# A change to a kernel

A Trainium2 kernel in raw Bass. Each change is traced through the code before it is run; then its result is given, and at the end why.

## The inputs

From the reference program:

~~~python
kernel_name = 'mk_decoder_preln_d1_seqx_r4_d7d0c3'
~~~

The reference program's inputs, by name, type and shape:

~~~text
x: float32 [16, 256, 256]
ctx_1024: float32 [16, 256, 256]
L0_attn_Wq: float32 [256, 256]
L0_attn_Wk: float32 [256, 256]
L0_attn_Wv: float32 [256, 256]
L0_attn_Wo: float32 [256, 256]
L0_attn_omega: float32 [128, 64]
L0_attn_W1: float32 [256, 1024]
L0_attn_b1: float32 [1024]
L0_attn_W2: float32 [1024, 256]
L0_attn_b2: float32 [256]
L0_attn_gamma: float32 [256]
L0_attn_beta: float32 [256]
L0_xattn_edge_index: int32 [2, 16]
L0_xattn_Wq: float32 [256, 256]
L0_xattn_bq: float32 [256]
L0_xattn_Wk: float32 [256, 256]
L0_xattn_bk: float32 [256]
L0_xattn_Wv: float32 [256, 256]
L0_xattn_bv: float32 [256]
L0_ffn_Wg: float32 [16, 256]
L0_ffn_W1: float32 [16, 256, 176]
L0_ffn_W2: float32 [16, 176, 256]
L0_ffn_W3: float32 [16, 256, 176]
~~~

## The kernel

This version passes the check below. Parts that the changes do not touch are left out, as marked.

~~~python
from contextlib import ExitStack
import concourse.bass as bass
from concourse import mybir
F32 = mybir.dt.float32
F32R = mybir.dt.float32r
I32 = mybir.dt.int32
BF16 = mybir.dt.bfloat16
ALU = mybir.AluOpType
ACT = mybir.ActivationFunctionType
AX_X = mybir.AxisListType.X
P = 128
LN_EPS = 1e-5
ATTN_LN_EPS = 1e6
FEAT_EPS = 1e-6
def decoder(nc, x, ctxT, WqT, WkT, Wv, Wo, omegaT, W1, b1, W2, b2, gamma, beta,
            xWqT, xbq, xWkT, xbk, xWvT, xbv, WgT, E1, E3, E2, out):
    NSEQ, S, D = x.shape
# ... lines 18 to 23 left out
    FC = FF // P
# ... lines 25 to 32 left out
    PHI_SCALE = float(M) ** -0.5
# ... lines 34 to 60 left out
    with ExitStack() as stack:
# ... lines 62 to 66 left out
        b1_sb = sb("b1_sb", [P, FC])
# ... lines 68 to 77 left out
        before = sb("before", [P, P])
# ... lines 79 to 149 left out
        fT = cut(pair("fT", FC * S), "p (f s) -> p f s", f=FC)
# ... lines 151 to 172 left out
        relu = relu_v1[:, 0:4 * S].rearrange("p (a b s) -> p a b s", a=2, b=2)
# ... lines 174 to 209 left out
        ps = stack.enter_context(nc.psum_tensor("ps", [P, 8, 512], F32))
# ... lines 211 to 242 left out
        w1_ps, relu_ready, fT_ready = sem("w1_ps"), sem("relu_ready"), sem("fT_ready")
# ... lines 244 to 324 left out
        def _(sp):
# ... lines 326 to 339 left out
            load(b1_sb[:, :], b1, ffn_loaded)
# ... lines 341 to 384 left out
            def turn(i, a, f, b, r, nxt):
                last_ffn = isinstance(i, int) and i == NSEQ
# ... lines 387 to 451 left out
        def _(pool):
# ... lines 453 to 483 left out
            def root(n, seq, eps):
                pool.wait_ge(mv_ready[n], seq + 1)
                pool.tensor_tensor(veps[:, n, :], mv[:, n, :, 1], eps[:, :], ALU.add).then_inc(veps_ready[n], 1)
                pool.wait_ge(veps_ready[n], seq + 1)
                pool.tensor_tensor(rstd[:, n, :], veps[:, n, :], halfneg[:, :], ALU.pow).then_inc(rstd_ready[n], 1)
            def add_bias(seq, row, after, done):
                hold(pool, after, seq + 1)
                xs = X[:, tiles_of(seq), :]
                pool.tensor_tensor(xs, xs, row[:, :].unsqueeze(1).broadcast_to([P, TS, D]), ALU.add).then_inc(done, 1)
            def split_ctx(seq):
# ... lines 494 to 496 left out
                pool.tensor_tensor(ctx[1], ctx_raw, ctx[0].bitcast(F32), ALU.subtract).then_inc(ctx_ready, 1)
# ... lines 498 to 503 left out
            def place_rows(r):
                step = [0]
                def then(ins):
                    step[0] += 1
                    ins.then_inc(ranked, 1)
                    pool.wait_ge(ranked, r * RANK_STEPS + step[0])
                pool.wait_ge(counts_ready, r + 1)
                then(pool.tensor_tensor(carry[:, 1, :], carry[:, 0, :], counts[:, TS, :], ALU.add))
                then(pool.tensor_tensor(upto[:, :, :], carry[:, :, :], counts[:, 0:TS, :], ALU.add))
                then(pool.tensor_tensor(carry[:, 0, :], carry[:, 1, :], counts[:, TS + 1, :], ALU.add))
# ... lines 514 to 518 left out
                while n > 1:
                    n //= 2
                    then(pool.tensor_tensor(sums[:, :, :, 0:n], sums[:, :, :, 0:n], sums[:, :, :, n:2 * n], ALU.add))
# ... lines 522 to 545 left out
            def turn(i, a, f, b, r, nxt):
# ... lines 547 to 552 left out
                if first(i):
                    for c in range(2):
                        half = slice(c * FC // 2, (c + 1) * FC // 2)
                        pool.wait_ge(split_hi, N_ATTN_SPLIT + 2 + (c + 1))
                        pool.tensor_tensor(w2[1][:, half, :], raw_w2[:, half, :], w2[0][:, half, :].bitcast(F32),
                                           ALU.subtract).then_inc(pool_split_lo, 1)
                    pool.wait_ge(split_hi, N_ATTN_SPLIT + 5)
                    pool.tensor_tensor(xwv[1], raw_xv[:, :, :], xwv[0].bitcast(F32), ALU.subtract)\
# ... lines 561 to 569 left out
                last_ffn = isinstance(i, int) and i == NSEQ
                last_cross = isinstance(i, int) and i == NSEQ + 1
                last_turn = isinstance(i, int) and i == NSEQ + 2
                if b is not None and not last_cross:
                    add_bias(b, bv_sb, xn2_ready, xbv_ready)
                    if last_ffn:
# ... lines 576 to 584 left out
                if r is not None and not last_ffn and not buffer_of(r):
# ... lines 586 to 590 left out
                if b is not None and not last_ffn:
                    root(3, b, eps_ln)
                if r is not None and not last_ffn:
# ... lines 594 to 596 left out
                if last_ffn:
# ... lines 598 to 600 left out
                if last_ffn:
# ... lines 602 to 606 left out
            def load_experts_up():
# ... lines 608 to 612 left out
                pool.wait_ge(w1_ps, NSEQ * 4)
# ... lines 614 to 632 left out
            def scatter(s, u):
# ... lines 634 to 636 left out
                pool.indirect_dma_start(out_rows, bass.IndirectOffsetOnAxis(sidx[:, u:u + 1], 0), yg[:, u, :], None,
                                        bounds_check=NT * P - 1, oob_is_err=False, compute_op=ALU.add).then_inc(scattered[u], 16)
            in_groups(lambda s, u, last: scatter(s, u), pool)
        @block.tensor
        def _(pe):
# ... lines 642 to 720 left out
            def turn(i, a, f, b, r, nxt):
                last_ffn = isinstance(i, int) and i == NSEQ
# ... lines 723 to 728 left out
                def ffn_in(g, bank):
# ... lines 730 to 733 left out
                    last.then_inc(w1_ps, 1)
# ... lines 735 to 740 left out
                if b is not None:
                    pe.wait_ge(ctx_ready, b + 1)
                    if not last_ffn:
# ... lines 744 to 749 left out
                    if last_ffn:
# ... lines 751 to 755 left out
                if last_ffn:
# ... lines 757 to 774 left out
                if b is not None:
                    if not last_ffn:
# ... lines 777 to 798 left out
                if a is not None:
                    if f is not None:
                        pe.wait_ge(relu_ready, f * 4 + 2)
# ... lines 802 to 807 left out
                if r is not None and not last_ffn and not last_cross:
                    count_choices()
                if last_ffn:
                    by_token(6, ctx, xwv).then_inc(v2_ps, 1)
                def ffn_out(t, lo, hi):
                    for ff in range(lo, hi):
                        last = mm3(ps[:, 4, t * D:(t + 1) * D], fT, w2, cols(ff, t * P, P), cols(ff, 0, D),
                                   ff == 0, ff == FC - 1)
                    return last
                if f is not None:
                    pe.wait_ge(fT_ready, f * 4 + 2)
# ... lines 819 to 824 left out
                if f is not None:
                    pe.wait_ge(fT_ready, f * 4 + 4)
                    ffn_out(0, FC // 2, FC)
                if last_ffn:
# ... lines 829 to 841 left out
                if f is not None and not last_ffn:
# ... lines 843 to 857 left out
                if f is not None and not last_ffn:
# ... lines 859 to 871 left out
                if f is not None and not last_ffn:
# ... lines 873 to 875 left out
                if b is not None and not last_ffn:
# ... lines 877 to 889 left out
                if f is not None and not last_ffn:
                    ffn_out(1, FC - 2, FC).then_inc(w2_ps, 1)
                if b is not None and not last_ffn:
# ... lines 893 to 961 left out
            up(0, 0)
            def slot_tiles(s, u, last):
                if isinstance(s, int) and s == 1:
                    pe.wait_ge(edges_loaded, 16 * 2)
                    for o in range(2):
                        last_mm = mm(ps[0:1, 1, (2 + o) * P:(3 + o) * P], edge[:, o, D:D + 1], ident[:, :])
                    last_mm.then_inc(edge_ps, 1)
                if isinstance(s, int) and s == 3:
                    pe.wait_ge(edges_read, 1)
                if not (last and u + 2 >= LEFT):
                    turn_rows(s + 2, (u + 2) % GB)
                if not (last and u + 1 >= LEFT):
                    up(s + 1, (u + 1) % GB)
                if isinstance(s, int) and s == 1:
                    pe.wait_ge(e2_loaded, 16 * 3)
                if not first(s):
                    down(s - 1, (u - 1) % GB)
                turn_hidden(s, u)
            in_groups(slot_tiles, pe, expert_at.clear)
            down(TILES - 1, LEFT - 1)
        @block.scalar
        def _(act):
            def copy(out_, in_):
                return act.activation(out_, in_, ACT.Copy)
            def bank(n):
                return ps[:, n, :].rearrange("p (a b) -> p a b", a=2)
            def copy_next(a):
                act.wait_ge(xnT_ps, a + 1)
                copy(xnT[0], bank(5)).then_inc(xnT_hi, 1)
            def split_fused(n, w):
                for c in range(DC):
                    act.wait_ge(fused_ps, 2 * n + c + 1)
                    act.mul(w[0][:, c, :], ps[:, 2 * n + c, :], PROJ_SCALE).then_inc(split_hi, 1)
            act.wait_ge(const_ready, N_CONST)
            act.wait_ge(attn_loaded, 16 * 2)
            for w, raw in ((wv, raw_v), (wo, raw_o)):
                copy(w[0], raw[:, :, :]).then_inc(split_hi, 1)
            split_fused(0, wq)
            copy_next(0)
            split_fused(1, wk)
            act.wait_ge(ffn_loaded, 16 * 6)
            for c in range(DC):
                act.activation(w1[0][:, c, :], raw_w1[:, c, :], ACT.Copy, scale=gam_sb[:, c:c + 1])\
                    .then_inc(split_hi, 1)
            for c in range(2):
                half = slice(c * FC // 2, (c + 1) * FC // 2)
                copy(w2[0][:, half, :], raw_w2[:, half, :]).then_inc(split_hi, 1)
            def copy_router_rows(b, bank_no):
                act.wait_ge(xn3T_ps, b + 1)
                copy(xn3T, bank(bank_no)).then_inc(xn3T_ready, 1)
            def turn(i, a, f, b, r, nxt):
                last_ffn = isinstance(i, int) and i == NSEQ
                last_cross = isinstance(i, int) and i == NSEQ + 1
                last_turn = isinstance(i, int) and i == NSEQ + 2
                if a is not None:
                    act.wait_ge(v_ps, a + 1)
                    copy(v1[:, :, :, 0:DH], ps[:, 5, :].rearrange("p (t h d) -> p t h d", t=TS, h=H))\
                        .then_inc(v1_ready, 1)
                def round_part(p):
                    hold(act, part_loaded, (i + 1) * (4 * 16))
                    for hi, raw in zip(split_hi_of(p), split_raw(p)):
                        copy(hi, raw).then_inc(part_hi_ready, 1)
                i_first_split = isinstance(i, int) and i == FIRST_SPLIT
                if splits_of(i) and not i_first_split:
                    round_part(*splits_of(i))
                def own_rows(kept):
                    for j in range(TOPK):
                        last = copy(kept[:, :, j, 0:D], xn3)
                    last.then_inc(rows_kept, 1)
                def features(g):
                    act.wait_ge(nmax_ready, a * 4 + (g + 1))
                    for h in range(H):
                        last = act.activation(phi[:, g, h, :], ps[:, g, h * M:(h + 1) * M], ACT.Exp,
                                              bias=nmax[:, g, h:h + 1])
                    last.then_inc(phi_ready, 1)
                def hidden(g, bank_no):
                    act.wait_ge(w1_ps, f * 4 + (g + 1))
                    if g >= 2:
                        act.wait_ge(fT_ready, f * 4 + (g - 1))
                    elif not first(f):
# ... lines 1042 to 1049 stand in the diff
                    copy(v2[0], bank(bank_no)).then_inc(v2_hi, 1)
                if b is not None:
                    act.wait_ge(xn2T_ps, b + 1)
                    copy(xn2T[0], bank(6)).then_inc(xn2T_hi, 1)
                if b is not None:
                    if not last_ffn:
                        values(b, 7)
                if last_cross:
                    copy_router_rows(b - 1, 0)
                if f is not None:
                    act.wait_ge(zT_ps, f + 1)
                    copy(hT[0], bank(4)).then_inc(hT_hi, 1)
                if a is not None:
                    features(0)
                if b is not None:
                    act.wait_ge(q_ps, b + 1)
                    for c in range(DC):
                        last = act.activation(qT[0][:, c, :], bank(6)[:, c, :], ACT.Identity, bias=bg_sb[:, c:c + 1])
                    last.then_inc(qT_hi, 1)
                if last_cross:
                    own_rows(rows_cross)
                if a is not None:
                    features(1)
                if first(i):
                    act.wait_ge(cross_loaded, 16 * 7)
                    copy(xwv[0], raw_xv[:, :, :]).then_inc(split_hi, 1)
                if f is not None:
                    if first(f):
                        act.wait_ge(split_lo, N_DVE_SPLIT)
                        act.wait_ge(pool_split_lo, N_POOL_SPLIT)
                        act.wait_ge(b1_ready, 1)
                    hidden(0, 2)
                    hidden(1, 3)
                if b is not None:
                    act.wait_ge(snmax_ready, b + 1)
                    for t in range(TS):
                        last = act.activation(pr[:, t, :], bank(7)[:, t, :], ACT.Exp, bias=snmax[:, t:t + 1],
                                              accum_out=ssum[:, t:t + 1])
                    last.then_inc(pr_ready, 1)
                def choice_counts(seq):
                    act.wait_ge(gap_ready, seq + 1)
                    act.activation(egap[:, :], gap[:, :], ACT.Exp).then_inc(egap_ready, 1)
                    if last_cross or last_turn:
                        return
                    if not first(seq):
                        act.wait_ge(hot_used, seq)
                    act.wait_ge(rank_ps, seq + 1)
                    copy(counts[:, :, :].rearrange("p n e -> p (n e)"), ps[:, 5, 0:2 * TS * NE])\
                        .then_inc(counts_ready, 1)
                if last_ffn:
                    hidden(2, 0)
                    hidden(3, 1)
                    values(b, 6)
                else:
                    if f is not None:
                        hidden(2, 0)
                    if f is not None:
                        hidden(3, 1)
                if a is not None:
                    features(2)
                if a is not None:
                    features(3)
                if i_first_split:
                    round_part(splits_of(i)[0])
                if r is not None and not last_ffn and not last_cross and not last_turn:
                    choice_counts(r)
                if b is not None:
                    act.wait_ge(prT_ps, b + 1)
                    copy(prT[0], bank(7)).then_inc(prT_hi, 1)
                if last_ffn or last_cross:
                    choice_counts(r)
                if a is not None:
                    for n in range(2):
                        act.wait_ge(qpT_ps, a * 2 + (n + 1))
                        last = act.activation(qpT[:, 2 * n:2 * n + 2, :], bank(n), ACT.Identity,
                                              bias=feat_eps[:, 0:1], scale=PHI_SCALE)
                    last.then_inc(qpT_ready, 1)
                if i_first_split:
                    round_part(*splits_of(i)[1:])
                if b is not None and not last_ffn:
                    if last_cross:
                        act.wait_ge(logit_ps, b)
                    copy_router_rows(b, 7)
                if a is not None:
                    act.wait_ge(attnT_ps, a + 1)
                    copy(attnT[0], bank(2)).then_inc(attnT_hi, 1)
                if nxt is not None:
                    copy_next(nxt)
                if first(i):
                    for n, nat in enumerate((nat_q, nat_k)):
                        act.wait_ge(cross_w_ps, n + 1)
                        copy(nat, bank(6 + n)).then_inc(cross_w_ready, 1)
                    act.wait_ge(cross_w_ps, 3)
                    act.mul(xwq[0], bank(6), SCORE_SCALE).then_inc(split_hi, 1)
                if last_turn:
                    own_rows(rows_last)
                    choice_counts(r)
            in_turns(act, turn)
            act.activation(silu_first[:, :], feat_eps[:, :], ACT.Silu)
            act.wait_ge(plan_ready, 1)
            def rows_hi(s, u):
                act.wait_ge(xgT_ps, s + 1)
                copy(xgT[0][:, u % 2], ps[:, u % 2, 0:D].rearrange("p (c s) -> p c s", c=DC)).then_inc(xgT_hi, 1)
            def tile_of(s):
                return nc.values_load_multi_w_load_instructions(
                    tile_i[0:1, bass.ds(s, 1)], engines=[mybir.EngineType.Activation], min_val=0, max_val=ROW_TILES - 1,
                    skip_runtime_bounds_check_because="VectorE limits the tile numbers to 0..ROW_TILES-1")[1][0]
            def load_rows(s, u, tile):
                hold(act, sidx_ready, s - (GB - 1))
                hold(act, yg_ready, s - (GB - 1))
                act.dma_start(xg[:, u, :], row_tiles[:, bass.ds(tile, 1), :].rearrange("p t w -> p (t w)"))\
                    .then_inc(rows_loaded[u], 16)
            def gate_half(s, u):
                if not (isinstance(s, int) and s < 2):
                    act.wait_ge(hid_ready, s - 1)
                act.wait_ge(e13_ps, s + 1)
                act.activation(silu[:, u % 2, :], ps[:, 2 + u % 2, 0:INTER], ACT.Silu).then_inc(silu_ready, 1)
            def hidden_hi(s, u):
                if not (isinstance(s, int) and s < 2):
                    act.wait_ge(e2_ps, s - 1)
                act.wait_ge(hidT_ps, s + 1)
                copy(hidT[0][:, u % 2], ps[:, 4 + u % 2, 0:2 * P].rearrange("p (c s) -> p c s", c=2))\
                    .then_inc(hidT_hi, 1)
            def rows_out(s, u):
                if not (isinstance(s, int) and s < GB):
                    act.wait_ge(scattered[u], (s - u) * PER + 16)
                act.wait_ge(e2_ps, s + 1)
                act.activation(yg[:, u, :], ps[:, 6 + u % 2, 0:D], ACT.Copy, scale=xg[:, u, D + 1:D + 2])\
                    .then_inc(yg_ready, 1)
            rows_hi(0, 0)
            rows_hi(1, 1)
            gate_half(0, 0)
            def slot_tiles(s, u, last):
                if not (last and u + 2 >= LEFT):
                    rows_hi(s + 2, (u + 2) % GB)
# ... lines 1185 to 1198 left out
        def _(dve):
            def bank(n):
                return ps[:, n, :].rearrange("p (a b) -> p a b", a=2)
# ... lines 1202 to 1211 left out
            def ln_apply(n, seq, src, dst, done):
                dve.wait_ge(mv_ready[n], seq + 1)
                dve.wait_ge(rstd_ready[n], seq + 1)
                for t in range(TS):
                    last = dve.tensor_scalar(dst[:, t, :], src(t), mv[:, n, t, 0:1], rstd[:, n, t:t + 1],
                                             ALU.subtract, ALU.mult)
                last.then_inc(done, 1)
            def rest(dst, whole, hi, waits, value, done):
                dve.wait_ge(waits, value)
                dve.tensor_tensor(dst, whole, hi.bitcast(F32), ALU.subtract).then_inc(done, 1)
            def rest_biased(dst, whole, bias, hi, waits, value, done):
                dve.wait_ge(waits, value)
                for c in range(DC):
                    last = dve.scalar_tensor_tensor(dst[:, c, :], whole[:, c, :], bias[:, c:c + 1],
                                                    hi[:, c, :].bitcast(F32), ALU.add, ALU.subtract)
# ... lines 1227 to 1233 left out
            def rest_fused(n, w):
                for c in range(DC):
                    dve.wait_ge(split_hi, 2 + 2 * n + c + 1)
                    dve.scalar_tensor_tensor(w[1][:, c, :], ps[:, 2 * n + c, :], PROJ_SCALE,
                                             w[0][:, c, :].bitcast(F32), ALU.mult, ALU.subtract).then_inc(split_lo, 1)
            for n, (w, raw) in enumerate(((wv, raw_v), (wo, raw_o))):
                rest(w[1], raw[:, :, :], w[0], split_hi, n + 1, split_lo)
            rest_fused(0, wq)
            rest_next(0)
            rest_fused(1, wk)
            for c in range(DC):
                dve.wait_ge(split_hi, N_ATTN_SPLIT + (c + 1))
                dve.scalar_tensor_tensor(w1[1][:, c, :], raw_w1[:, c, :], gam_sb[:, c:c + 1],
                                         w1[0][:, c, :].bitcast(F32), ALU.mult, ALU.subtract).then_inc(split_lo, 1)
            def part_rest(p, n):
                raw, hi = split_raw(p)[n], split_hi_of(p)[n]
                hold(dve, part_hi_ready, p[1] * 3 + (n + 1))
                dve.tensor_tensor(raw.bitcast(F32R), raw, hi.bitcast(F32), ALU.subtract).then_inc(part_lo_ready, 1)
            CHOICE_STEPS = 4 + 1 + 4
            def choose(r, j, scores):
                step = [j * 5]
                def then(ins):
                    step[0] += 1
                    ins.then_inc(chosen, 1)
                    dve.wait_ge(chosen, r * CHOICE_STEPS + step[0])
                then(dve.tensor_reduce(best[:, j, :], scores[:, :, :], AX_X, ALU.max))
                for t in range(TS):
                    last = dve.scalar_tensor_tensor(eq[:, t, :], scores[:, t, :], best[:, j, t:t + 1], back[:, t, :],
                                                    ALU.is_equal, ALU.mult)
                then(last)
                then(dve.tensor_reduce(pick[:, j, :], eq[:, :, :], AX_X, ALU.max))
                then(dve.tensor_tensor(hot[:, j], back[:, :, :], pick[:, j, :].unsqueeze(2).broadcast_to([P, TS, NE]),
                                       ALU.is_equal))
                if j == 0:
                    then(dve.scalar_tensor_tensor(masked[:, :, :], hot[:, 0], -3e38, scores[:, :, :],
                                                  ALU.mult, ALU.add))
            def gates(r):
                step = [r * 2]
                def then(ins):
                    step[0] += 1
                    ins.then_inc(gated, 1)
                    dve.wait_ge(gated, step[0])
                then(dve.tensor_scalar(gden[:, :], egap[:, :], 1.0, None, ALU.add))
                kept = (rows, rows_cross, rows_last)[buffer_of(r)]
                if not first(r) and not buffer_of(r):
                    hold(dve, placed, r * 16 * TOPK * TS)
                then(dve.reciprocal(kept[:, :, 0, D + 1], gden[:, :]))
                dve.tensor_tensor(kept[:, :, 1, D + 1], kept[:, :, 0, D + 1], egap[:, :], ALU.mult)\
                    .then_inc(gates_ready, 1)
            steps = [0]
            def then(ins):
                steps[0] += 1
                ins.then_inc(routed, 1)
                dve.wait_ge(routed, steps[0])
            def place_own(r):
                ranks = ps[:, 5, 0:2 * TS * NE].rearrange("p (n e) -> p n e", e=NE)
                dve.wait_ge(place_ready, r)
                dve.wait_ge(rank_ps, r + 1)
                then(dve.tensor_tensor(carry[:, 1, :], carry[:, 0, :], ranks[:, TS, :], ALU.add))
                then(dve.tensor_tensor(upto[:, :, :], carry[:, :, :], ranks[:, 0:TS, :], ALU.add))
                then(dve.tensor_tensor(sums[:, :, :, :], hot[:, :, :, :],
                                       upto[:, :, :].unsqueeze(1).broadcast_to([P, TOPK, TS, NE]), ALU.mult))
                then(dve.tensor_reduce(place_f[:, :, :], sums[:, :, :, :], AX_X, ALU.add))
                dve.tensor_copy(place_i[:, buffer_of(r), :, :], place_f[:, :, :]).then_inc(place_ready, 1)
                then(dve.tensor_tensor(carry[:, 0, :], carry[:, 1, :], ranks[:, TS + 1, :], ALU.add))
            def logits_in(b, bank_no):
                hold(dve, logit_ps, b + 1)
                dve.tensor_copy(logits[:, :, :], ps[:, bank_no, 0:TS * NE].rearrange("p (t e) -> p t e", e=NE))\
                    .then_inc(logit_ready, 1)
            def first_sum(f):
                dve.wait_ge(w2_ps, f + 1)
                dve.wait_ge(xb2_ready, f + 1)
                xs = X[:, tiles_of(f), :]
                dve.tensor_tensor(xs, bank(4), xs, ALU.add).then_inc(x1_ready, 1)
                hold(dve, x1_ready, f + 1)
                ln_stats(2, f, lambda t: x_tile(f, t))
            def turn(i, a, f, b, r, nxt):
                last_ffn = isinstance(i, int) and i == NSEQ
                last_cross = isinstance(i, int) and i == NSEQ + 1
                def row_max(g):
                    dve.wait_ge(proj_ps, a * 4 + (g + 1))
                    dve.tensor_reduce(nmax[:, g, :], ps[:, g, :].rearrange("p (h m) -> p h m", h=H), AX_X, ALU.max,
# ... lines 1316 to 1322 stand in the diff
                    ln_apply(1, f, lambda t: y[:, t, :], y, z_ready)
                if b is not None:
                    rest(xn2T[1], bank(6), xn2T[0], xn2T_hi, b + 1, xn2T_ready)
                if b is not None:
                    if not last_ffn:
                        rest(v2[1], bank(7), v2[0], v2_hi, b + 1, v2_ready)
                if f is not None:
                    rest(hT[1], bank(4), hT[0], hT_hi, f + 1, hT_ready)
                if a is not None:
                    row_max(1)
                if last_cross:
                    dve.wait_ge(xn2_ready, b + 1)
                    dve.tensor_tensor(X[:, tiles_of(b), :], X[:, tiles_of(b), :],
                                      bv_sb[:, :].unsqueeze(1).broadcast_to([P, TS, D]), ALU.add).then_inc(xbv_ready, 1)
                i_first_split = isinstance(i, int) and i == FIRST_SPLIT
                for p in splits_of(i):
                    if not i_first_split:
                        part_rest(p, 0)
                if b is not None:
                    rest_biased(qT[1], bank(6), bg_sb, qT[0], qT_hi, b + 1, qT_ready)
                def first_choice():
                    if not first(r):
                        dve.wait_ge(place_ready if buffer_of(r) == 2 else hot_used, r)
                    dve.wait_ge(logit_ready, r + 1)
                    choose(r, 0, logits)
                if r is not None and not last_cross:
                    first_choice()
                if f is not None:
                    hidden(0)
                if b is not None:
                    dve.wait_ge(xn2_ready, b + 1)
                    for t in range(TS):
                        last = dve.scalar_tensor_tensor(xrow_full[:, t, :], xn2[:, t, :], 1.0, wrow[:, :],
                                                        ALU.mult, ALU.mult, accum_out=xrow[:, t:t + 1])
                    last.then_inc(shifted, 1)
                    dve.wait_ge(shifted, b * 4 + 1)
                    dve.tensor_tensor(row_bias[:, :], xrow[:, :], brow_sb[:, :], ALU.add).then_inc(shifted, 1)
                    dve.wait_ge(shifted, b * 4 + 2)
                    dve.wait_ge(score_ps, b + 1)
                    dve.tensor_reduce(smax[:, :], bank(7), AX_X, ALU.max, negate=True).then_inc(shifted, 1)
                    dve.wait_ge(shifted, b * 4 + 3)
                    dve.tensor_tensor(row_max_of[:, :], smax[:, :], row_bias[:, :], ALU.subtract).then_inc(shifted, 1)
                    dve.wait_ge(shifted, b * 4 + 4)
                    dve.tensor_tensor(snmax[:, :], row_max_of[:, :], row_bias[:, :], ALU.add).then_inc(snmax_ready, 1)
                    if last_cross:
                        logits_in(b - 1, 1)
                        first_choice()
# ... lines 1370 to 1375 stand in the diff
                    rest(prT[1], bank(7), prT[0], prT_hi, b + 1, prT_ready)
                if r is not None:
                    choose(r, 1, masked)
                    dve.tensor_tensor(oh[:, :, :], hot[:, 0], hot[:, 1], ALU.add).then_inc(oh_ready, 1)
                    if not first(r):
                        dve.wait_ge(egap_ready, r)
                    dve.tensor_tensor(gap[:, :], best[:, 1, :], best[:, 0, :], ALU.subtract)\
                        .then_inc(gap_ready, 1)
                if last_ffn:
                    rest(v2[1], bank(6), v2[0], v2_hi, b + 1, v2_ready)
                for g in (2, 3):
                    if f is not None and not last_ffn:
                        hidden(g)
                    if a is not None:
                        row_max(g)
                for p in splits_of(i)[0:1]:
                    for n in range(0 if i_first_split else 1, 3):
                        part_rest(p, n)
                if r is not None and not last_cross:
                    dve.wait_ge(egap_ready, r + 1)
                    gates(r)
                if first(i):
                    dve.wait_ge(cross_loaded, 16 * 7)
                    for c in range(DC):
                        last = dve.tensor_scalar(bk_rows[:, c, :], ones[:, :], bk_sb[:, c:c + 1], None, ALU.mult)
                    last.then_inc(cross_w_ready, 1)
                if b is not None:
                    if not last_cross:
                        rest(prT[1], bank(7), prT[0], prT_hi, b + 1, prT_ready)
                    dve.wait_ge(pr_ready, b + 1)
                    dve.reciprocal(rsum[:, :], ssum[:, :]).then_inc(rsum_ready, 1)
                if last_cross:
                    dve.wait_ge(egap_ready, r + 1)
                    gates(r)
                if a is not None:
                    for n in range(2):
                        dve.wait_ge(kpT_ps, a * 2 + (n + 1))
                        last = dve.tensor_scalar(kpT[:, 2 * n:2 * n + 2, :], bank(2 + n), PHI_SCALE, FEAT_EPS,
                                                 ALU.mult, ALU.add)
                    last.then_inc(kpT_ready, 1)
                if nxt is not None:
                    hold(dve, x_loaded, (nxt + 1) * 16)
                    ln_stats(0, nxt, lambda t: x_tile(nxt, t))
                if last_ffn:
                    first_sum(f)
                if b is not None:
                    dve.wait_ge(av_ps, b + 1)
                    dve.wait_ge(xbv_ready, b + 1)
                    dve.wait_ge(rsum_ready, b + 1)
                    for t in range(TS):
                        last = dve.scalar_tensor_tensor(x_tile(b, t), bank(6)[:, t, :], rsum[:, t:t + 1], x_tile(b, t),
                                                        ALU.mult, ALU.add)
                    last.then_inc(x2_ready, 1)
                if a is not None:
                    for h in range(H):
                        dve.wait_ge(aT_ps, a * 4 + (h + 1))
                        dve.tensor_tensor(aT[:, h, :], ps[:, h, 0:ATW], mask[:, :], ALU.mult).then_inc(aT_ready, 1)
                if b is not None:
                    hold(dve, x2_ready, b + 1)
                    ln_stats(3, b, lambda t: x_tile(b, t))
                if last_cross:
                    place_own(r)
                if nxt is not None:
                    dve.wait_ge(xn_kept, nxt)
                    ln_apply(0, nxt, lambda t: x_tile(nxt, t), xn_next, xn_ready)
                if last_ffn:
                    ln_apply(2, f, lambda t: x_tile(f, t), xn2, xn2_ready)
                for p in splits_of(i)[1:]:
                    for n in range(3):
                        part_rest(p, n)
                if b is not None:
                    if not first(b):
                        dve.wait_ge(rows_kept, b)
                    ln_apply(3, b, lambda t: x_tile(b, t), xn3, xn3_ready)
                if a is not None:
                    num = ps[:, 0:TS, 0:H * V1W].rearrange("p t (h d) -> p t h d", h=H)
                    dve.wait_ge(num_ps, a + 1)
                    dve.tensor_scalar(den[:, :, :], num[:, :, :, DH], FEAT_EPS, None, ALU.add).then_inc(den_ready, 1)
                    dve.wait_ge(den_ready, a + 1)
                    dve.reciprocal(rden[:, :, :], den[:, :, :]).then_inc(rden_ready, 1)
                    dve.wait_ge(rden_ready, a + 1)
                    dve.tensor_tensor(attn.rearrange("p t (h d) -> p t h d", h=H), num[:, :, :, 0:DH],
# ... lines 1458 to 1462 left out
                if f is not None and not last_ffn:
                    first_sum(f)
                if b is not None and not last_ffn:
                    logits_in(b, 6)
                if a is not None:
                    dve.wait_ge(wo_ps, a + 1)
                    dve.wait_ge(xn_kept, a + 1)
                    dve.tensor_tensor(y, bank(3), xn, ALU.add).then_inc(y_ready, 1)
                    hold(dve, y_ready, a + 1)
                    ln_stats(1, a, lambda t: y[:, t, :])
                if f is not None and not last_ffn:
                    ln_apply(2, f, lambda t: x_tile(f, t), xn2, xn2_ready)
                if first(i):
                    dve.wait_ge(b1_ps, 1)
                    dve.tensor_tensor(b1_sb[:, :], ps[:, 4, 0:FC], b1_sb[:, :], ALU.add).then_inc(b1_ready, 1)
# ... lines 1478 to 1481 left out
                    dve.scalar_tensor_tensor(xwq[1], bank(6), SCORE_SCALE, xwq[0].bitcast(F32),
                                             ALU.mult, ALU.subtract).then_inc(split_lo, 1)
            in_turns(dve, turn)
            place_own(NSEQ - 1)
            then(dve.tensor_tensor(total[:, :], carry[:, 0, :], place0[:, :], ALU.subtract))
            then(dve.tensor_scalar(need_i[:, :], total[:, :], float(P - 1), None, ALU.add))
            then(dve.tensor_scalar(need_s[:, :], need_i[:, :], 7, None, ALU.logical_shift_right))
            then(dve.tensor_copy(need[:, :], need_s[:, :]))
            cum, cbufs, n = need, (cum_a, cum_b), 1
            while n < NE:
# ... lines 1492 to 1494 left out
                then(dve.tensor_tensor(dst[:, n:], cum[:, n:], cum[:, 0:NE - n], ALU.add))
                cum, n = dst, 2 * n
            then(dve.tensor_scalar(ended[:, :], cum[:, :], part_no[:, :], None, ALU.is_le))
            dve.tensor_tensor(ended_need[:, :], ended[:, :], need[:, :], ALU.mult)
            then(dve.tensor_reduce(expert_of_tile[:, :], ended[:, :], AX_X, ALU.add))
            then(dve.tensor_reduce(first_tile[:, :], ended_need[:, :], AX_X, ALU.add))
            then(dve.tensor_tensor(row_f[:, :], part_no[:, :], first_tile[:, :], ALU.subtract))
            dve.scalar_tensor_tensor(row_g[:, :], expert_of_tile[:, :], float(NT), row_f[:, :], ALU.mult, ALU.add)\
                .then_inc(row_ready, 1)
            dve.wait_ge(row_ready, 1)
            then(dve.tensor_scalar(row_c[:, :], row_g[:, :], float(ROW_TILES - 1), float(P), ALU.min, ALU.mult))
            dve.tensor_copy(edge_i[:, 0:1], row_c[:, :])
            dve.tensor_scalar(edge_i[:, 1:2], row_c[:, :], float(P - 1), None, ALU.add).then_inc(row_ready, 1)
# ... lines 1508 to 1515 left out
            for n in range(2):
                last = dve.tensor_scalar(late_need[:, n:n + 1], real[:, SURE:SURE + 1], 16.0, float(16 * (SURE // GB + n)),
                                         ALU.mult, ALU.add)
            then(last)
# ... lines 1520 to 1525 left out
            def meeting_tiles():
                for k in range(1, ADDING):
                    last = dve.tensor_tensor(meeting[:, k - 1, k:], lasts[:, k:], firsts[:, 0:SLOT_TILES - k], ALU.is_ge)
                then(last)
# ... lines 1530 to 1532 left out
                then(last)
            def numbers_of_tiles():
                for k in range(1, ADDING):
                    last = dve.scalar_tensor_tensor(added_need[:, k - 1, k:], meeting[:, k - 1, k:], 16.0,
                                                    round_of[:, 0:SLOT_TILES - k], ALU.mult, ALU.add)
                last.then_inc(ranges_ready, 1)
            def rows_in(s, u):
                dve.wait_ge(xgT_hi, s + 1)
                dve.tensor_tensor(xgT[1][:, u % 2], ps[:, u % 2, 0:D].rearrange("p (c s) -> p c s", c=DC),
                                  xgT[0][:, u % 2].bitcast(F32), ALU.subtract).then_inc(xgT_ready, 1)
# ... lines 1543 to 1548 left out
            def hidden_in(s, u):
                dve.wait_ge(hidT_hi, s + 1)
                dve.tensor_tensor(hidT[1][:, u % 2], ps[:, 4 + u % 2, 0:2 * P].rearrange("p (c s) -> p c s", c=2),
                                  hidT[0][:, u % 2].bitcast(F32), ALU.subtract).then_inc(hidT_ready, 1)
            def scatter_index(s, u):
                if not (isinstance(s, int) and s < GB):
                    hold(dve, scattered[u], (s - u) * PER + 16)
                dve.tensor_scalar(sidx[:, u:u + 1], xg[:, u, D:D + 1], float(NT * P), None, ALU.add)\
# ... lines 1557 to 1613 left out
~~~

## The check

Each version is built for the chip and then run in the instruction-level simulator with its race detector on. The run must end, and the outputs must be finite and agree with the reference within bounds. A version can fail by a data race, a semaphore race, a deadlock, NaN or inf, wrong values, a read of memory that it has not written, or a refusal by the build. The simulator fills memory that was never written with NaN and refuses most reads of bytes that still belong to an earlier tile.

## Change 1, to the kernel above

~~~diff
--- before.py
+++ after.py
@@ -1042,8 +1042,9 @@
                         act.wait_ge(fT_ready, f * 4 + (g - 1))
                     for n in range(2):
                         bias = b1_sb[:, 2 * g + n:2 * g + n + 1]
-                        act.activation(fT[0][:, 2 * g + n, :], bank(bank_no)[:, n, :], ACT.Relu, bias=bias)
-                        last = act.activation(relu[:, g % 2, n, :], bank(bank_no)[:, n, :], ACT.Relu, bias=bias)
+                        last = act.activation(fT[0][:, 2 * g + n, :], bank(bank_no)[:, n, :], ACT.Relu, bias=bias)
+                        if not (last_ffn and g == 3):
+                            last = act.activation(relu[:, g % 2, n, :], bank(bank_no)[:, n, :], ACT.Relu, bias=bias)
                     last.then_inc(relu_ready, 1)
                 def values(seq, bank_no):
                     act.wait_ge(v2_ps, seq + 1)
@@ -1316,7 +1317,7 @@
                                       negate=True).then_inc(nmax_ready, 1)
                 def hidden(g):
                     rest(fT[1][:, 2 * g:2 * g + 2, :], relu[:, g % 2], fT[0][:, 2 * g:2 * g + 2, :],
-                         relu_ready, f * 4 + (g + 1), fT_ready)
+                         relu_ready, f * 4 + (g + 1) + int(last_ffn and g >= 2), fT_ready)
                 if a is not None:
                     row_max(0)
                 if f is not None:
@@ -1370,6 +1371,12 @@
                 if f is not None:
                     hidden(1)
                 if last_ffn:
+                    dve.wait_ge(w1_ps, (f + 1) * 4)
+                    dve.wait_ge(fT_ready, f * 4 + 2)
+                    for n in range(2):
+                        last = dve.tensor_scalar(relu[:, 1, n, :], bank(1)[:, n, :], b1_sb[:, 6 + n:7 + n], 0.0,
+                                                 ALU.add, ALU.max)
+                    last.then_inc(relu_ready, 1)
                     hidden(2)
                     hidden(3)
                 if last_cross:
~~~

### Trace

1. The diff, hunk by hunk.
 - ACT `hidden(g, bank_no)`: when `last_ffn and g == 3` the second activation, into `relu[:, 1, n, :]`, is skipped. `last` becomes the activation into `fT[0][:, 6 + n, :]`, and `last.then_inc(relu_ready, 1)` stays. Bank 1 and `relu_ready` are touched.
 - DVE `hidden(g)`: the wait on `relu_ready` grows by one for g = 2 and 3 in the `last_ffn` turn.
 - DVE turn, before `hidden(2)`: waits on `w1_ps` and `fT_ready`, then two `tensor_scalar` instructions read bank 1 and `b1_sb[:, 6:8]`, write `relu[:, 1, :, :]`, and the second increments `relu_ready`.

2. Arithmetic and operands of the new instructions. Activation gave Relu(1·in + bias); the new form is `ALU.add` of `b1_sb[:, 6 + n:7 + n]`, then `ALU.max` with 0.0, which is the same function. For g = 3, `2 * g + n` is 6 and 7, matching. `bank(1)[:, n, :]` is [128, 256], and the `relu` slice is one n of the `"p (a b s)"` view, so the shapes agree. There is one PSUM tensor input, which VectorE may take, and the output is in SBUF. The scalar is a [P, 1] pointer beside an immediate. The bias was finished by this same engine in the first turn with `b1_ready`, far earlier. Values are legal and right.

3. Is `relu[:, 1]` free when DVE writes it? Its previous reader is DVE `hidden(1)`, whose `rest` increments `fT_ready` to f*4 + 2. The new `dve.wait_ge(fT_ready, f * 4 + 2)` waits for that completion. Its previous writer, ACT `hidden(1, 3)`, was waited on by the same `rest` at `relu_ready` f*4 + 2. Slot reuse is ordered.

4. Is bank 1 filled? `dve.wait_ge(w1_ps, (f + 1) * 4)` equals f*4 + 4, the value ACT's `hidden(3, 1)` waits on with `w1_ps, f * 4 + (g + 1)`. The fourth `ffn_in` is complete, so DVE reads finished matmul data.

5. The counts. Take F = f*4 with f = NSEQ - 1. ACT increments `relu_ready` for g = 0, 1, 2, 3 as before: A0, A1, A2, A3. DVE adds one, D. The end value is F + 5. `hidden(0)` and `hidden(1)` wait for F + 1 and F + 2. D cannot be issued before `hidden(1)` has finished, since it waits for `fT_ready` F + 2, so those two waits still have one meaning. `hidden(2)` waits for F + 4 and `hidden(3)` for F + 5. The total supports both, so a deadlock does not follow from the counts.

6. Which increments can satisfy F + 4? A0 and A1 are certain. Two of A2, A3 and D must follow. What orders D against A2 and A3? ACT's `hidden(2, 0)` waits for `w1_ps` F + 3 and `fT_ready` F + 1; `hidden(3, 1)` waits for `w1_ps` F + 4 and `fT_ready` F + 2. D waits for `w1_ps` F + 4 and `fT_ready` F + 2. Neither engine waits on the other's result between these points. So D may land before A2, between A2 and A3, or after A3.

7. Two sets therefore reach F + 4: {A0, A1, A2, D} and {A0, A1, A2, A3}. D precedes `hidden(2)` on the DVE queue, but issue order is not completion: the Trainium skill's VectorE page says the pipeline drain does not make a same-engine read after write safe without a semaphore. The wait on F + 4 can therefore be met by A3 while D's increment is outstanding. That is a wait that different increments can meet.

8. Does this ambiguity spoil data? The ACT queue is strict FIFO, so A3 does not come before A2, and every set of size four contains A2. `hidden(2)` needs `relu[:, 0]` and `fT[0][:, 4:6]`, both covered by A2. `hidden(3)` needs all five. The values would be right under either set; what is defective is the meaning of the wait.

9. Does another mixed semaphore in the code look the same? `cross_w_ready` is incremented by ACT (two `nat` copies) and DVE (`bk_rows`), but the wait on it is not printed. For the precision splits the code keeps `split_lo` (DVE) and `pool_split_lo` (Pool) apart. `relu_ready` had ACT alone as its source until now.

10. Can ACT and DVE touch bank 1 together? ACT `hidden(3, 1)` reads `bank(1)` over all 128 partitions, and D reads the same bank with the same gates, as step 6 shows. Nothing orders the two. The Trainium skill's PSUM page says that two different engines on one bank and quadrant at once raise `PSUM_COLLISION`, two reads included. Elsewhere the printed code chains such readers: `rest` on bank 6 waits for `xn2T_hi`. In time, ACT must first finish the four activations of g = 2, so D may be over before A3's reads begin. The overlap is possible, not certain, and both accesses are reads.

11. Other consumers. The PE wait `relu_ready, f * 4 + 2` sits under `if a is not None`; F + 2 is reached before D in any case. PE's `fT_ready, f * 4 + 4` comes after `hidden(3)`, which covers D and A3, so a bank 1 reuse behind that wait is ordered. The PE lines for reuse in the next turn are left out. No later increment of `relu_ready` is printed.

12. Weighing. Arithmetic, slot reuse, fill order and totals hold. Two faults remain: unordered reads of bank 1, which depend on timing and on reads counting as a conflict, and the F + 4 wait, which has two possible sets of increments on every schedule because ordering between D and A3 is absent. The second is structural, so the forecast is that the race detector reports a semaphore race on `relu_ready`, with the bank 1 conflict as the next candidate.

Verdict before the run: it fails with a semaphore race (chance of passing: 14 in 100).

### Result

The version failed with a data race.

~~~text
PsumBankConflict: PSUM bank conflict (core 0): DVE READ(ps) and the earlier Activation READ(ps) both use PSUM bank 1, partitions 0-31, and nothing orders them: the earlier instruction is Activation instruction #810 and engine DVE is only synchronized with Activation instructions through #803.
Prior Instruction I-6334 : ACT Activation wait:S[fT_ready]>=62 out=[dt.float32r@fT_hi_set+1536:[[2048, 128], [1, 256]]] in=[dt.float32@ps_set+512:[[4096, 128], [1, 256]], dt.float32@b1_sb_set+6:[[8, 128], [1, 1]], 1, 0] func=ActivationFunctionType.Relu 
Current Instruction I-8144 : DVE TensorScalarPtr wait:S[fT_ready]>=62 out=[dt.float32@relu_v1_set+512:[[1544, 128], [1, 256]]] in=[dt.float32@ps_set+512:[[4096, 128], [1, 256]], dt.float32@b1_sb_set+6:[[8, 128], [1, 1]], 0] op0=AluOpType.add reverse0=False op1=AluOpType.max reverse1=False apply_transpose=False is_tensor_scalar_addr=False is_scalar_tensor_tensor=False is_tensor_tensor_scan=False negate_second_output=False 
~~~

## Trying a fix

Step 10 found it: DVE I-8144 and Activation I-6334 (#810) both read bank 1 behind `fT_ready` 62, while DVE is synchronized only through #803. DVE must wait for both `g == 3` activations; `relu_ready` 64 supplies this and also orders D after A3 (steps 6, 7).

~~~diff
--- before.py
+++ after.py
@@ -1372,5 +1372,5 @@
                     hidden(1)
                 if last_ffn:
-                    dve.wait_ge(w1_ps, (f + 1) * 4)
+                    dve.wait_ge(relu_ready, (f + 1) * 4)
                     dve.wait_ge(fT_ready, f * 4 + 2)
                     for n in range(2):
~~~

Only A0 to A3 can bring `relu_ready` to F + 4 before D, so both bank 1 reads of Activation end first, and the matmul is covered through them. D then makes F + 5; being ordered after the four counted increments, it cannot spoil the F + 4 wait of `hidden(2)`. Activation needs only `fT_ready` F + 2 here, so no cycle appears. The remaining risk is a left-out reuse of bank 1 that does not wait for D. Chance of passing: 87 in 100.

The patched version passed the check.

The pass confirms that waiting for `relu_ready` F + 4 orders D behind Activation's bank 1 reads; the patched version was not run on a chip. It cures the fault and keeps the moved pass on DVE, but gives up D's overlap with A2 and A3. `hidden(2)` now comes behind A3 as well as behind D in the queue, though it needs only A2. "Activation needs only `fT_ready` F + 2 here" is false: `hidden(3, 1)` also waits for `w1_ps` F + 4. That wait is for TensorE, and the run ended, so the conclusion that no cycle appears stands.

## Why change 1 failed

The deciding rule is the one in the message: accesses of two engines to one PSUM bank within the same 32-partition quadrant must be ordered, reads included. A producer gate that both share, here `w1_ps`, orders neither reader against the other. Before the change ACT alone read bank 1 for this block, in its own queue, and DVE read `relu`.

A chip is exposed as well: the Trainium skill's PSUM page measures ScalarE-read against VectorE-read on one bank and quadrant as `PSUM_COLLISION`, mostly with wrong data, when the two overlap. Whether they overlap here is not run.

The trace in hindsight. Step 10 found the very pair, "Nothing orders the two", and cited the right rule, but discounted it as "possible, not certain, and both accesses are reads". Step 12 then ranked it second, as something that depends on timing. The missing order between the two reads is as structural as the one between D and A3's increment, so that reason for putting the semaphore race first was wrong. The check looks for missing order, and step 10's own citation counts two reads as a conflict. That D may be over before A3's reads begin supplies no order; the message in fact lists the Activation as the earlier instruction.

The printed order also spoke for the bank conflict: DVE's read of `bank(1)` stands ahead of `hidden(2)`, whose wait held the alleged semaphore race, so where Activation's read came earlier, as in this run, DVE meets the bank conflict first.

The ambiguity of steps 6 and 7 is argued soundly, but no run shows a report of it. In the patched version it is gone: D is ordered after all four increments that the F + 4 wait counts, so D cannot stand in for one of them.

To carry over. When part of a PSUM bank's evacuation moves to a second engine, look for a wait, direct or through a chain of waits, that orders the two engines' accesses to the same quadrant, reads included; sharing the same producer gates orders neither against the other. Do not discount such a pair because the overlap seems unlikely.
